# A change to a kernel

A Trainium2 kernel in raw Bass. Each change is traced through the code before it is run; then its result is given, and at the end why.

## The inputs

From the reference program:

~~~python
kernel_name = 'mk_audio_tower_d2_tok_audfeat512_r4_27d2d0'
~~~

The reference program's inputs, by name, type and shape:

~~~text
x: float32 [64, 375, 2]
L0_tok_W: float32 [256, 128]
L0_tok_b: float32 [128]
L0_tok_gamma: float32 [128]
L0_tok_beta: float32 [128]
L0_attn_proxy: float32 [16, 128]
L0_ffn_W_q: float32 [128, 1024]
L0_ffn_keys: float32 [8, 64, 2, 64]
L0_ffn_down_embed: float32 [16384, 128]
L0_ffn_up_embed: float32 [16384, 128]
L1_attn_We1: float32 [512, 128]
L1_attn_be1: float32 [512]
L1_attn_We2: float32 [128, 512]
L1_attn_be2: float32 [128]
L1_attn_Wk1: float32 [512, 128]
L1_attn_bk1: float32 [512]
L1_attn_Wk2: float32 [256, 512]
L1_attn_bk2: float32 [256]
L1_ffn_gate_w: float32 [128, 8]
L1_ffn_gate_b: float32 [8]
L1_ffn_w1: float32 [8, 128, 256]
L1_ffn_b1: float32 [8, 256]
L1_ffn_w2: float32 [8, 256, 128]
L1_ffn_b2: float32 [8, 128]
~~~

## The kernel

This version passes the check below. Parts that the changes do not touch are left out, as marked.

~~~python
from contextlib import ExitStack
import concourse.bass as bass
from concourse import mybir
F32 = mybir.dt.float32
ALU = mybir.AluOpType
ACT = mybir.ActivationFunctionType
AX = mybir.AxisListType
D = 128
CLIPS, PATCHES = 64, 4
BLOCK = 128
TILES = CLIPS * PATCHES // 128
PROXIES = 16
HEADS, KEYS, DKEY, TOPK = 8, 64, 64, 16
GROUPS, GHEADS = 2, 4
SCORED = ((0, 1), (1, 2), (2, 4), (4, 6), (6, 8))
WEIGHED = ((0, 4), (4, 6), (6, 8))
HIDDEN = 512
CH = HIDDEN // 128
EXPERTS, FCH = 8, 2
BIASES_AT = (5, 2)
NORMS = 5
TOK_EPS, LN_EPS = 1e-3, 1e-5
REMOVED = -3.4028234663852886e38
TAKEN = 3.0e38
RECTS = [(i, max(i, 1), TOPK // (i + 1)) for i in (0, 1, 2, 4, 8)]
PAIRS = sum(ni * nj for _, ni, nj in RECTS)
CONST = dict(ident=128, gamma=D, beta=D, causal=128, proxy=PROXIES, beta_col=1)
LATER = dict(clip=128, down=PAIRS, be1=CH, bk1=CH, bk2=2, b1=EXPERTS * FCH, gate=EXPERTS,
             gate_b=EXPERTS, be2=D)
ROWS = dict(up=D, b2=D)
MLPW = dict(we1=HIDDEN, wk1=HIDDEN, we2=CH * D, wk2=CH * 2 * D)
def columns(pack):
    at, out = 0, {}
    for name, width in pack.items():
        out[name] = slice(at, at + width)
        at += width
    return out, at
def build(nc, patches_in, tok_w_in, tok_b_in, const_in, later_in, rows_in, keyw_in, mlpw_in, w1_in, w2_in, out):
    with ExitStack() as ctx:
        def sb(name, shape):
            return ctx.enter_context(nc.sbuf_tensor(name, shape, F32))
        def bank(name):
            return ctx.enter_context(nc.psum_tensor(name, [128, 512], F32))
        def sem(name):
            return ctx.enter_context(nc.semaphore(name))
        def each(name):
            return [sem(f"{name}{t}") for t in range(TILES)]
# ... lines 48 to 133 left out
        busy = ctx.enter_context(nc.sbuf_tensor("busy", [128, 256], mybir.dt.bfloat16))
        chain = [bank(f"chain{t}") for t in range(TILES)]
        wide = [bank(f"wide{i}") for i in range(6)]
        patches_s = [sem(f"patches_in{t}") for t in range(TILES)]
        keyw_s = [sem(f"keyw_in{b}") for b in range(2)]
        tok_w_s, tok_b_s, const_s, later_s, rows_s, mlpw_s, w1_s, w2_s, stored = (
            sem(n) for n in ("tok_w_in", "tok_b_in", "const_in", "later_in", "rows_in", "mlpw_in",
                             "w1_in", "w2_in", "stored"))
        consts_set, busy_set, bias_rows_set = sem("consts_set"), sem("busy_set"), sem("bias_rows_set")
        proxy_mean_done, proxy_c_ready = sem("proxy_mean_done"), sem("proxy_c_ready")
        keymat_done, keymat_ready = sem("keymat_done"), sem("keymat_ready")
        stats_ready, var_ready, lnvar_ready, rstd_ready, h_ready, xn_ready, xt_done, xt_ready = (
            each(n) for n in ("stats_ready", "var_ready", "lnvar_ready", "rstd_ready", "h_ready",
                              "xn_ready", "xt_done", "xt_ready"))
        proj_done, scaled_ready, rstd_diag_ready, h0_t_done, h0_t_ready, h0_centred_ready, rstd_sq_ready = (
            sem(n) for n in ("proj_done", "scaled_ready", "rstd_diag_ready", "h0_t_done", "h0_t_ready",
                             "h0_centred_ready", "rstd_sq_ready"))
        (prods_done, prods_t_done, prod_max, prods_ready, prods_t_ready, mix_ready, mix_sum, mix_inv,
         mix_t_done, mix_t_ready, att_done, att_ready, att_out, total_diag_ready, z_done, z_ready,
         kappa_ready) = (sem(n) for n in (
            "prods_done", "prods_t_done", "prod_max", "prods_ready", "prods_t_ready", "mix_ready", "mix_sum",
            "mix_inv", "mix_t_done", "mix_t_ready", "att_done", "att_ready", "att_out", "total_diag_ready",
            "z_done", "z_ready", "kappa_ready"))
        gelu_t_done, gelu_t_ready = sem("gelu_t_done"), sem("gelu_t_ready")
        (scores_done, down_done, scores_ready, gelu_ready, best8, rest_ready, best16, pairs_ready,
         shifted_ready, expo_ready, pair8, left8_ready, pair16, left16_ready, taken_ready, negbest_ready,
         norm16_ready, inv16_ready, expert_w_done, expert_t_ready, up_done) = (sem(n) for n in (
            "scores_done", "down_done", "scores_ready", "gelu_ready", "best8", "rest_ready",
            "best16", "pairs_ready", "shifted_ready", "expo_ready", "pair8", "left8_ready",
            "pair16", "left16_ready", "taken_ready", "negbest_ready", "norm16_ready", "inv16_ready",
            "expert_w_done", "expert_t_ready", "up_done"))
        chosen_ready = [sem(f"chosen_ready{n}") for n in range(len(WEIGHED))]
        share_ready = [sem(f"share_ready{n}") for n in range(len(WEIGHED))]
        mlp_done = [sem(f"mlp_done{i}") for i in range(3)]
        mlp_ready = [sem(f"mlp_ready{i}") for i in range(3)]
        (key_done, query_done, embs_done, key_ready,
         query_ready, embs_ready, logits_done, logits_ready, logit_max, clip_ready, clip_inv,
         clip_t_done, clip_t_ready, clip_out) = (sem(n) for n in (
            "key_done", "query_done", "embs_done",
            "key_ready", "query_ready", "embs_ready", "logits_done", "logits_ready", "logit_max",
            "clip_ready", "clip_inv", "clip_t_done", "clip_t_ready", "clip_out"))
        (gate_done, gate_ready, gate_sorted, gate_two, gate_neg_ready, gate_left_ready,
         gate_exp_ready, gate_w_ready, gate_sum, gate_inv, gate_t_done, gate_t_ready, b2_done,
         hid_done, hid_ready, expert_done, gate_raw_ready, b2_ready) = (sem(n) for n in (
            "gate_done", "gate_ready", "gate_sorted", "gate_two", "gate_neg_ready",
            "gate_left_ready", "gate_exp_ready", "gate_w_ready", "gate_sum", "gate_inv",
            "gate_t_done", "gate_t_ready", "b2_done", "hid_done", "hid_ready", "expert_done",
            "gate_raw_ready", "b2_ready"))
        acc_ready = each("acc_ready")
        h_bias_ready = sem("h_bias_ready")
        score_bank = [(wide[0], wide[1], wide[4], wide[5], wide[2]),
                      (wide[3], wide[0], wide[1], wide[5], wide[2])]
        fold_bank = [wide[2], wide[3]]
        down_bank = wide[4]
        prods_bank = (wide[4], wide[1])
        proxy_bank = wide[1]
        z_bank = (wide[0], wide[3])
        mlp_bank = [(wide[4], chain[t], wide[5]) for t in range(TILES)]
        hid_bank = (wide[0], wide[1], wide[4])
        expert_bank = [(wide[2], wide[3]) * 3 + (wide[5], wide[2]),
                       (wide[3], wide[5], wide[2], chain[0]) * 2]
        block = ctx.enter_context(nc.Block())
        @block.sync
        def _(sp):
            sp.dma_start(tok_w[:, :, :], tok_w_in).then_inc(tok_w_s, 16)
            sp.wait_ge(bias_rows_set, 1)
            sp.dma_start(bias_rows[0:1, :], tok_b_in).then_inc(tok_b_s, 16)
            sp.dma_start(patches[:, 1, :, :], patches_in[:, 1, :, :]).then_inc(patches_s[1], 16)
            for b in range(2):
                sp.dma_start(keyw[:, b, :, :], keyw_in[:, b, :, :]).then_inc(keyw_s[b], 16)
            sp.dma_start(later[:, :], later_in).then_inc(later_s, 16)
            sp.dma_start(rows[:, :], rows_in).then_inc(rows_s, 16)
            sp.dma_start(mlpw[:, :], mlpw_in).then_inc(mlpw_s, 16)
            sp.dma_start(w1[:, :, :, :], w1_in).then_inc(w1_s, 16)
            sp.dma_start(w2[:, :, :, :], w2_in).then_inc(w2_s, 16)
            for t in range(TILES):
                sp.wait_ge(acc_ready[t], EXPERTS)
                sp.dma_start(out[t * 128:(t + 1) * 128, :], acc[:, t, EXPERTS, :]).then_inc(stored, 16)
            sp.wait_ge(stored, 16 * TILES)
        @block.gpsimd
        def _(pool):
            pool.memset(ones[:, :], 1.0).then_inc(consts_set, 1)
            pool.memset(eps[:, 0:1], TOK_EPS).then_inc(consts_set, 1)
            pool.memset(eps[:, 1:2], LN_EPS).then_inc(consts_set, 1)
            for t in range(TILES):
                pool.memset(gate[:, t, EXPERTS:16], REMOVED).then_inc(consts_set, 1)
            def build_pairs(t, g):
                hs = slice(g * GHEADS, (g + 1) * GHEADS)
                pool.wait_ge(best16, 2 * HEADS * t + 2 * GHEADS * (g + 1))
                at = 0
                for i0, ni, nj in RECTS:
                    shape = [128, GHEADS, ni, nj]
                    pool.tensor_tensor(
                        pairs[:, t, hs, at:at + ni * nj].rearrange("p h (i j) -> p h i j", j=nj),
                        best[:, t, hs, 0, i0:i0 + ni].unsqueeze(3).to_broadcast(shape),
                        best[:, t, hs, 1, 0:nj].unsqueeze(2).to_broadcast(shape),
                        ALU.add).then_inc(pairs_ready, 1)
                    at += ni * nj
                pool.wait_ge(pairs_ready, len(RECTS) * (GROUPS * t + g + 1))
                if g == 0:
                    pool.wait_ge(kappa_ready, t + 1)
                pool.tensor_scalar(negbest[:, t, hs], pairs[:, t, hs, 0], kappa[:, t:t + 1], -1.0,
                                   ALU.mult, ALU.mult).then_inc(negbest_ready, 1)
                pool.tensor_tensor(
                    shifted[:, t, hs, :], pairs[:, t, hs, :],
                    pairs[:, t, hs, 0:1].to_broadcast([128, GHEADS, PAIRS]),
                    ALU.subtract).then_inc(shifted_ready, 1)
            def pair_weights(t):
                h0, h1 = WEIGHED[0]
                hs = slice(h0, h1)
                pool.wait_ge(left16_ready, HEADS * t + h1)
                pool.tensor_scalar(taken[:, t, :, :], left16[:, t, hs, :], REMOVED, None,
                                   ALU.is_equal).then_inc(taken_ready, 1)
                pool.wait_ge(taken_ready, t + 1)
                pool.wait_ge(expo_ready, GROUPS * t + (h1 - 1) // GHEADS + 1)
                pool.tensor_tensor(chosen[:, t, hs, :], taken[:, t, :, :], expo[:, t, hs, :],
                                   ALU.mult).then_inc(chosen_ready[0], 1)
            def divide(t, n):
                hs = slice(*WEIGHED[n])
                pool.wait_ge(chosen_ready[n], t + 1)
                pool.wait_ge(inv16_ready, len(WEIGHED) * t + n + 1)
                pool.tensor_tensor(
                    share[:, t, hs, :], chosen[:, t, hs, :],
                    inv16[:, t, hs].unsqueeze(2).to_broadcast([128, hs.stop - hs.start, PAIRS]),
                    ALU.mult).then_inc(share_ready[n], 1)
            def add_value_bias(t):
                if t == 0:
                    pool.wait_ge(later_s, 16)
                pool.wait_ge(h_ready[t], 3)
                pool.tensor_tensor(h_bias[:, t, :], h[:, t, 2, :], later[:, LC["be2"]],
                                   ALU.add).then_inc(h_bias_ready, 1)
            def centre_h0(t):
                pool.wait_ge(h_ready[t], 1)
                pool.wait_ge(var_ready[t], 2)
                pool.tensor_tensor(h0_centred[:, t, :], h[:, t, 0, :],
                                   mv[:, t, 1, 0:1].to_broadcast([128, D]), ALU.subtract)\
                    .then_inc(h0_centred_ready, 1)
            def spread_total(t):
                if t == 0:
                    pool.wait_ge(const_s, 16)
                pool.wait_ge(mix_sum, t + 1)
                pool.tensor_tensor(total_diag[:, t, :], ident, total[:, t, 0:1].to_broadcast([128, 128]),
                                   ALU.mult).then_inc(total_diag_ready, 1)
            for t in range(TILES):
                centre_h0(t)
            for t in range(TILES):
                spread_total(t)
            for t in range(TILES):
                for g in range(GROUPS):
                    build_pairs(t, g)
                pair_weights(t)
                divide(t, 0)
                divide(t, 1)
                add_value_bias(t)
        @block.tensor
        def _(pe):
            def stay_warm(n, bank=wide[5]):
                for _ in range(n):
                    nc.tensor.matmul(bank[:, 0:256], busy[:, 0:128], busy[:, :],
                                     start=True, stop=True)
            def project(t):
                if t == 0:
                    pe.wait_ge(consts_set, 1)
                    pe.wait_ge(tok_b_s, 16)
                nc.tensor.matmul(chain[t][:, 0:D], ones[:, :], bias_rows[:, :], start=True, stop=False)
                if t == 0:
                    pe.wait_ge(tok_w_s, 16)
                pe.wait_ge(patches_s[t], 16)
                for c in range(2):
                    last = nc.tensor.matmul(chain[t][:, 0:D], patches[:, t, c, :],
                                            tok_w[:, c, :], start=False, stop=(c == 1))
                last.then_inc(proj_done, 1)
            def proxy_mean():
                pe.wait_ge(const_s, 16)
                nc.tensor.matmul(proxy_bank[:, 0:PROXIES], ones[:, :], proxy_t, start=True, stop=True)\
                    .then_inc(proxy_mean_done, 1)
            def turn_h0(t):
                pe.wait_ge(scaled_ready, t + 1)
                pe.wait_ge(rstd_diag_ready, t + 1)
                nc.tensor.matmul(chain[t][:, 128:256], scaled[:, t, :], rstd_diag[:, t, :],
                                 start=True, stop=True).then_inc(h0_t_done, 1)
            def fold_keys(h0, n):
                for hd in range(h0, h0 + n):
                    b, g = hd // GHEADS, hd % GHEADS
                    if g == 0:
                        pe.wait_ge(keyw_s[b], 16)
                    nc.tensor.matmul(fold_bank[b][:, g * 2 * KEYS:(g + 1) * 2 * KEYS],
                                     keyw[:, b, g, 0:D], keyw[:, b, g, D:],
                                     start=True, stop=True).then_inc(keymat_done, 1)
            def turn_x(t, n):
                pe.wait_ge(xn_ready[t], n - 1)
                nc.tensor.transpose(chain[t][:, 128:256], xn[:, t, n - 2, :], ident)\
                    .then_inc(xt_done[t], 1)
            def proxy_products(t):
                pe.wait_ge(h0_t_ready, t + 1)
                if t == 0:
                    pe.wait_ge(proxy_c_ready, 1)
                nc.tensor.matmul(chain[t][:, 256:256 + PROXIES], h0_t[:, t, :], proxy_c[:, :],
                                 start=True, stop=True).then_inc(prods_done, 1)
                nc.tensor.matmul(prods_bank[t][0:PROXIES, 384:512], proxy_c[:, :], h0_t[:, t, :],
                                 start=True, stop=True).then_inc(prods_t_done, 1)
            def turn_mix(t):
                pe.wait_ge(mix_ready, t + 1)
                nc.tensor.transpose(chain[t][0:PROXIES, 0:128], mix[:, t, :], ident)\
                    .then_inc(mix_t_done, 1)
            def proxy_attention(t):
                pe.wait_ge(prods_t_ready, t + 1)
                pe.wait_ge(mix_t_ready, t + 1)
                nc.tensor.matmul(chain[t][:, 128:256], prods_t[:, t, :], mix_t[:, t, :],
                                 start=True, stop=True).then_inc(att_done, 1)
            def residual_t(t):
                pe.wait_ge(h0_centred_ready, t + 1)
                pe.wait_ge(total_diag_ready, t + 1)
                if t == 1:
                    pe.wait_ge(keymat_ready, 2)
                nc.tensor.matmul(z_bank[t][:, 256:384], h0_centred[:, t, :], total_diag[:, t, :],
                                 start=True, stop=False)
            def proxy_output_t(t):
                pe.wait_ge(att_ready, t + 1)
                nc.tensor.matmul(z_bank[t][:, 256:384], h0_centred[:, t, :], att_t[:, t, :],
                                 start=False, stop=True).then_inc(z_done, 1)
            def proxy_output(t):
                nc.tensor.matmul(chain[t][:, 256:384], att_t[:, t, :], h0_centred[:, t, :],
                                 start=True, stop=True).then_inc(att_out, 1)
            def key_scores(t):
                pe.wait_ge(z_ready, t + 1)
                if t == 1:
                    pe.wait_ge(scores_ready, len(SCORED))
                for q, (h0, h1) in enumerate(SCORED):
                    if t == 0:
                        pe.wait_ge(keymat_ready, (h1 - 1) // GHEADS + 1)
                    nc.tensor.matmul(
                        score_bank[t][q][:, 0:(h1 - h0) * 2 * KEYS], z_t[:, t, :],
                        keymat[:, h0:h1, :, :].rearrange("f h a k -> f (h a k)"),
                        start=True, stop=True).then_inc(scores_done, 1)
            def down(t):
                if t == 0:
                    pe.wait_ge(later_s, 16)
                    pe.wait_ge(scores_ready, 3)
                pe.wait_ge(z_ready, t + 1)
                nc.tensor.matmul(down_bank[:, t * 64:t * 64 + PAIRS], z_t[:, t, :], later[:, LC["down"]],
                                 start=True, stop=True).then_inc(down_done, 1)
            def turn_gelu():
                pe.wait_ge(gelu_ready, TILES)
                for t in range(TILES):
                    nc.tensor.transpose(down_bank[0:PAIRS, 128 + t * 128:256 + t * 128], gelu[:, t, :], ident)\
                        .then_inc(gelu_t_done, 1)
            def sum_heads(t, n):
                h0, h1 = WEIGHED[n]
                pe.wait_ge(share_ready[n], t + 1)
                for hd in range(h0, h1):
                    last = nc.tensor.matmul(chain[t][0:PAIRS, 0:128], share[:, t, hd, :], ident,
                                            start=(hd == 0), stop=(hd == HEADS - 1))
                if h1 == HEADS:
                    last.then_inc(expert_w_done, 1)
            def expert_up(t):
                pe.wait_ge(expert_t_ready, t + 1)
                if t == 0:
                    pe.wait_ge(rows_s, 16)
                nc.tensor.matmul(chain[t][:, 256:384], expert_t[:, t, :], rows[0:PAIRS, RC["up"]],
                                 start=True, stop=True).then_inc(up_done, 1)
            def mlp_hidden(t):
                pe.wait_ge(xt_ready[t], 1)
                if t == 0:
                    pe.wait_ge(mlpw_s, 16)
                else:
                    pe.wait_ge(hid_ready, 3)
                for i in range(3):
                    units = ((0, 1), (2, 3), (0, 1, 2, 3))[i]
                    for c, u in enumerate(units):
                        last = nc.tensor.matmul(mlp_bank[t][i][:, c * 128:(c + 1) * 128],
                                                (wk1_t, we1_t)[i // 2][:, u * 128:(u + 1) * 128],
                                                xt[:, t, 0, :], start=True, stop=True)
                    last.then_inc(mlp_done[i], 1)
            def keys_queries(t):
                for half, done in enumerate((key_done, query_done)):
                    for c in range(CH):
                        if c % 2 == 0:
                            pe.wait_ge(mlp_ready[c // 2], 2 * (t + 1))
# ... lines 413 to 416 left out
            def values(t, c0, c1):
                if c0 == 0:
                    pe.wait_ge(mlp_ready[2], CH * (t + 1))
                for c in range(c0, c1):
                    last = nc.tensor.matmul(mlp_bank[t][2][:, 0:D], he[:, t, c, :], we2_t[:, c, :],
                                            start=(c == 0), stop=(c == CH - 1))
                if c1 == CH:
                    last.then_inc(embs_done, 1)
            def clip_logits(t):
                pe.wait_ge(key_ready, t + 1)
                pe.wait_ge(query_ready, t + 1)
                nc.tensor.matmul(chain[t][:, 0:128], kq[:, t, 1, :], kq[:, t, 0, :],
                                 start=True, stop=True).then_inc(logits_done, 1)
            def turn_clip(t):
                pe.wait_ge(clip_ready, t + 1)
                nc.tensor.transpose(chain[t][:, 128:256], clip_p[:, t, :], ident)\
                    .then_inc(clip_t_done, 1)
            def clip_output(t):
                pe.wait_ge(clip_t_ready, t + 1)
                pe.wait_ge(embs_ready, t + 1)
                nc.tensor.matmul(chain[t][:, 256:384], clip_t[:, t, :], embs[:, t, :],
                                 start=True, stop=True).then_inc(clip_out, 1)
            def gate_logits(t):
                pe.wait_ge(xt_ready[t], 2)
                nc.tensor.matmul(chain[t][:, 0:EXPERTS], xt[:, t, 1, :], later[:, LC["gate"]],
                                 start=True, stop=True).then_inc(gate_done, 1)
            def expert_hidden(t, e):
                n = EXPERTS * t + e
                if n == 0:
                    pe.wait_ge(w1_s, 16)
                if n >= len(hid_bank):
                    pe.wait_ge(hid_ready, n - len(hid_bank) + 1)
                for f in range(FCH):
                    last = nc.tensor.matmul(hid_bank[n % len(hid_bank)][:, f * 128:(f + 1) * 128],
                                            w1[:, e, f, :], xt[:, t, 1, :], start=True, stop=True)
                last.then_inc(hid_done, 1)
            def expert_output(t, e):
                if t == 0 and e == 0:
                    pe.wait_ge(w2_s, 16)
                to = expert_bank[t][e]
                before = [(p, b) for p in range(t + 1) for b in range(e if p == t else EXPERTS)
                          if expert_bank[p][b] is to]
                if before:
                    pe.wait_ge(acc_ready[before[-1][0]], before[-1][1] + 1)
                elif t == 1:
                    pe.wait_ge(b2_ready, 1)
                pe.wait_ge(hid_ready, EXPERTS * t + e + 1)
                for f in range(FCH):
                    last = nc.tensor.matmul(to[:, 0:D], hid[:, t, e, f, :],
                                            w2[:, e, f, :], start=(f == 0), stop=(f == FCH - 1))
                last.then_inc(expert_done, 1)
            def turn_gate(t):
                pe.wait_ge(gate_w_ready, t + 1)
                nc.tensor.transpose(chain[t][0:EXPERTS, 0:128], gate_w[:, t, :], ident)\
                    .then_inc(gate_t_done, 1)
            def gate_bias(t):
                pe.wait_ge(gate_t_ready, t + 1)
                nc.tensor.matmul(chain[t][:, 384:512], gate_t[:, t, :], rows[0:EXPERTS, RC["b2"]],
                                 start=True, stop=True).then_inc(b2_done, 1)
            pe.wait_ge(busy_set, 1)
            stay_warm(11)
            project(0)
            project(1)
            proxy_mean()
            stay_warm(6)
            turn_h0(0)
            fold_keys(0, 2)
            proxy_products(0)
            turn_h0(1)
            fold_keys(2, 2)
            turn_mix(0)
            proxy_products(1)
            proxy_attention(0)
            residual_t(0)
            fold_keys(4, 2)
            proxy_output_t(0)
            proxy_output(0)
            turn_mix(1)
            fold_keys(6, 2)
            key_scores(0)
            proxy_attention(1)
            residual_t(1)
            proxy_output_t(1)
            proxy_output(1)
            down(0)
            down(1)
            key_scores(1)
            turn_gelu()
            pe.wait_ge(scores_ready, len(SCORED) * TILES)
            pe.wait_ge(best16, 12)
            stay_warm(30, wide[3])
            sum_heads(0, 0)
            sum_heads(0, 1)
            sum_heads(0, 2)
            stay_warm(3, wide[3])
            expert_up(0)
            stay_warm(21, wide[3])
            turn_x(0, 2)
            stay_warm(3, wide[3])
            mlp_hidden(0)
            keys_queries(0)
            values(0, 0, 2)
            clip_logits(0)
            values(0, 2, CH)
            stay_warm(4, wide[3])
            turn_clip(0)
            stay_warm(3, wide[3])
            clip_output(0)
            stay_warm(9, wide[3])
            sum_heads(1, 0)
            turn_x(0, 3)
            sum_heads(1, 1)
            sum_heads(1, 2)
            gate_logits(0)
            expert_hidden(0, 0)
            expert_up(1)
            expert_hidden(0, 1)
            expert_hidden(0, 2)
            expert_output(0, 0)
            expert_output(0, 1)
            expert_hidden(0, 3)
            turn_x(1, 2)
            expert_output(0, 2)
            mlp_hidden(1)
            keys_queries(1)
            expert_output(0, 3)
            expert_hidden(0, 4)
# ... lines 544 to 570 left out
        def _(act):
            act.dma_start(patches[:, 0, :, :], patches_in[:, 0, :, :]).then_inc(patches_s[0], 16)
            act.dma_start(const[:, :], const_in).then_inc(const_s, 16)
            nc.scalar.preload_act_table_set("natural_log_exp_and_others")
            def inverse_std(t, n):
                act.wait_ge(var_ready[t], n + 1)
                e = 0 if n == 0 else 1
                nc.scalar.activation(lnvar[:, t, n:n + 1], mv[:, t, n, 1:2], ACT.Ln,
                                     bias=eps[:, e:e + 1]).then_inc(lnvar_ready[t], 1)
                act.wait_ge(lnvar_ready[t], n + 1)
                nc.scalar.activation(rstd[:, t, n:n + 1], lnvar[:, t, n:n + 1], ACT.Exp,
                                     scale=-0.5).then_inc(rstd_ready[t], 1)
            def spread_rstd(t):
                if t == 0:
                    act.wait_ge(const_s, 16)
                act.wait_ge(rstd_ready[t], 1)
                nc.scalar.activation(rstd_diag[:, t, :], ident, ACT.Copy, scale=rstd[:, t, 0:1])\
                    .then_inc(rstd_diag_ready, 1)
            def keep_h0_t(t):
                act.wait_ge(h0_t_done, t + 1)
                nc.scalar.activation(h0_t[:, t, :], chain[t][:, 128:256], ACT.Identity, bias=beta_col)\
                    .then_inc(h0_t_ready, 1)
            def square_rstd(t):
                act.wait_ge(lnvar_ready[t], 2)
                nc.scalar.activation(rstd_sq[:, t:t + 1], lnvar[:, t, 1:2], ACT.Exp, scale=-1.0)\
                    .then_inc(rstd_sq_ready, 1)
            def keep_z_t(t):
                act.wait_ge(z_done, t + 1)
                nc.scalar.activation(z_t[:, t, :], z_bank[t][:, 256:384], ACT.Copy).then_inc(z_ready, 1)
            def token_scale(t):
                act.wait_ge(mix_inv, t + 1)
                act.wait_ge(rstd_ready[t], 3)
                nc.scalar.activation(kappa[:, t:t + 1], rstd[:, t, 2:3], ACT.Copy, scale=inv[:, t, 0:1])\
                    .then_inc(kappa_ready, 1)
            def keep_xt(t, n):
                act.wait_ge(xt_done[t], n - 1)
                nc.scalar.activation(xt[:, t, n - 2, :], chain[t][:, 128:256], ACT.Copy)\
                    .then_inc(xt_ready[t], 1)
            def proxy_softmax(t):
                act.wait_ge(prods_ready, t + 1)
                act.wait_ge(rstd_ready[t], 2)
                nc.scalar.activation(mix[:, t, :], prods[:, t, :], ACT.Exp, scale=rstd[:, t, 1:2])\
                    .then_inc(mix_ready, 1)
            def keep_keymat(b):
                act.wait_ge(keymat_done, GHEADS * (b + 1))
                nc.scalar.activation(
                    keymat[:, b * GHEADS:(b + 1) * GHEADS, :, :].rearrange("f h a k -> f (h a k)"),
                    fold_bank[b][:, :], ACT.Copy).then_inc(keymat_ready, 1)
            def keep_scores(t, q):
                h0, h1 = SCORED[q]
                act.wait_ge(scores_done, len(SCORED) * t + q + 1)
                nc.scalar.activation(
                    scores[:, t, h0:h1, :, :].rearrange("p h a k -> p (h a k)"),
                    score_bank[t][q][:, 0:(h1 - h0) * 2 * KEYS], ACT.Copy).then_inc(scores_ready, 1)
            def expert_gelu(t):
                act.wait_ge(down_done, TILES)
                act.wait_ge(kappa_ready, t + 1)
                nc.scalar.activation(gelu[:, t, :], down_bank[:, t * 64:t * 64 + PAIRS], ACT.Gelu,
                                     scale=kappa[:, t:t + 1]).then_inc(gelu_ready, 1)
            def keep_gelu_t():
                act.wait_ge(gelu_t_done, TILES)
                nc.scalar.activation(gelu_t[:, :, :].rearrange("p t n -> p (t n)"),
                                     down_bank[0:PAIRS, 128:384], ACT.Copy).then_inc(gelu_t_ready, 1)
            def pair_exp(t, g):
                act.wait_ge(shifted_ready, GROUPS * t + g + 1)
                hs = slice(g * GHEADS, (g + 1) * GHEADS)
                nc.scalar.activation(expo[:, t, hs, :], shifted[:, t, hs, :], ACT.Exp,
                                     scale=kappa[:, t:t + 1])\
                    .then_inc(expo_ready, 1)
            def weight_sums(t, h0, h1):
                act.wait_ge(negbest_ready, GROUPS * t + (h1 - 1) // GHEADS + 1)
                for hd in range(h0, h1):
                    act.wait_ge(pair16, HEADS * t + hd + 1)
                    nc.scalar.activation(top_exp[:, t, hd, :], pair_top[:, t, hd, :], ACT.Exp,
                                         bias=negbest[:, t, hd:hd + 1], scale=kappa[:, t:t + 1],
                                         accum_out=norm16[:, t, hd:hd + 1])\
                        .then_inc(norm16_ready, 1)
            def mlp_relu(t, i):
                to, bias = ((hk, bk1), (he, be1))[i // 2]
                act.wait_ge(mlp_done[i], t + 1)
                for c, u in enumerate(((0, 1), (2, 3), (0, 1, 2, 3))[i]):
                    nc.scalar.activation(to[:, t, u, :], mlp_bank[t][i][:, c * 128:(c + 1) * 128],
                                         ACT.Relu, bias=bias[:, u:u + 1]).then_inc(mlp_ready[i], 1)
            def keep_keys(t):
                act.wait_ge(key_done, t + 1)
                nc.scalar.activation(kq[:, t, 0, :], mlp_bank[t][0][:, 0:128], ACT.Identity,
                                     bias=bk2[:, 0:1]).then_inc(key_ready, 1)
            def keep_queries(t):
                act.wait_ge(query_done, t + 1)
                nc.scalar.activation(kq[:, t, 1, :], mlp_bank[t][1][:, 0:128], ACT.Identity,
                                     bias=bk2[:, 1:2]).then_inc(query_ready, 1)
            def keep_embs(t):
                act.wait_ge(embs_done, t + 1)
                nc.scalar.activation(embs[:, t, :], mlp_bank[t][2][:, 0:D], ACT.Copy)\
                    .then_inc(embs_ready, 1)
            def clip_softmax(t):
                act.wait_ge(logit_max, t + 1)
                nc.scalar.activation(clip_p[:, t, :], logits[:, t, :], ACT.Exp,
                                     bias=negmax[:, t, 1:2], accum_out=total[:, t, 1:2])\
                    .then_inc(clip_ready, 1)
            def keep_clip_t(t):
                act.wait_ge(clip_t_done, t + 1)
                nc.scalar.activation(clip_t[:, t, :], chain[t][:, 128:256], ACT.Copy)\
                    .then_inc(clip_t_ready, 1)
            def gate_softmax(t):
                act.wait_ge(gate_neg_ready, t + 1)
                nc.scalar.activation(gate_exp[:, t, :], gate[:, t, 0:EXPERTS], ACT.Exp,
                                     bias=gate_neg[:, t:t + 1]).then_inc(gate_exp_ready, 1)
            def keep_gate_t(t):
                act.wait_ge(gate_t_done, t + 1)
                nc.scalar.activation(gate_t[:, t, :], chain[t][0:EXPERTS, 0:128], ACT.Copy)\
                    .then_inc(gate_t_ready, 1)
            def expert_relu(t, e):
                n = EXPERTS * t + e
                act.wait_ge(hid_done, n + 1)
                for f in range(FCH):
                    unit = e * FCH + f
                    last = nc.scalar.activation(
                        hid[:, t, e, f, :], hid_bank[n % len(hid_bank)][:, f * 128:(f + 1) * 128],
                        ACT.Relu, bias=b1[:, unit:unit + 1])
                last.then_inc(hid_ready, 1)
            act.wait_ge(consts_set, 3)
            inverse_std(0, 0)
            spread_rstd(0)
            inverse_std(1, 0)
            keep_h0_t(0)
            inverse_std(0, 1)
            spread_rstd(1)
            proxy_softmax(0)
            square_rstd(0)
            keep_h0_t(1)
            inverse_std(1, 1)
            keep_keymat(0)
            square_rstd(1)
            keep_z_t(0)
            proxy_softmax(1)
            keep_scores(0, 0)
            keep_scores(0, 1)
            keep_keymat(1)
            inverse_std(0, 2)
            token_scale(0)
            keep_scores(0, 2)
            keep_z_t(1)
            for q in range(3, len(SCORED)):
                keep_scores(0, q)
            inverse_std(1, 2)
            token_scale(1)
            for t in range(TILES):
                expert_gelu(t)
            nc.scalar.preload_act_table_set("natural_log_exp_and_others")
            for q in range(len(SCORED)):
                keep_scores(1, q)
            keep_gelu_t()
            pair_exp(0, 0)
            pair_exp(0, 1)
            weight_sums(0, 0, HEADS)
            inverse_std(0, 3)
            keep_xt(0, 2)
            for i in range(3):
                mlp_relu(0, i)
            keep_keys(0)
            pair_exp(1, 0)
            keep_queries(0)
            pair_exp(1, 1)
            weight_sums(1, 0, 3)
            clip_softmax(0)
            keep_embs(0)
            keep_clip_t(0)
            weight_sums(1, 3, 6)
            inverse_std(0, 4)
            weight_sums(1, 6, HEADS)
            keep_xt(0, 3)
            expert_relu(0, 0)
            gate_softmax(0)
            expert_relu(0, 1)
            inverse_std(1, 3)
            expert_relu(0, 2)
            keep_xt(1, 2)
            expert_relu(0, 3)
            mlp_relu(1, 0)
            mlp_relu(1, 2)
            keep_keys(1)
            keep_queries(1)
            expert_relu(0, 4)
            keep_gate_t(0)
            clip_softmax(1)
            keep_embs(1)
            keep_clip_t(1)
            expert_relu(0, 5)
            expert_relu(0, 6)
            inverse_std(1, 4)
            expert_relu(0, 7)
            keep_xt(1, 3)
# ... lines 764 to 770 left out
        def _(dve):
            dve.memset(busy[:, :], 1.0).then_inc(busy_set, 1)
            dve.memset(bias_rows[:, :], 0.0).then_inc(bias_rows_set, 1)
            def moments(t, n, src):
                nc.vector.bn_stats(stats[:, t, n, :], src).then_inc(stats_ready[t], 1)
                variance(t, n)
            def h_stats(t, n):
                dve.wait_ge(h_ready[t], n)
                nc.vector.bn_stats(stats[:, t, n, :], h[:, t, n - 1, :]).then_inc(stats_ready[t], 1)
            def variance(t, n):
                dve.wait_ge(stats_ready[t], n + 1)
                nc.vector.bn_aggr(mv[:, t, n, :], stats[:, t, n, :]).then_inc(var_ready[t], 1)
            def normalize(t, n):
                dve.wait_ge(rstd_ready[t], n + 1)
                nc.vector.tensor_scalar(xn[:, t, n - 3, :], h[:, t, n - 1, :], mv[:, t, n, 0:1],
                                        rstd[:, t, n:n + 1], ALU.subtract, ALU.mult)\
                    .then_inc(xn_ready[t], 1)
            def token_norm(t):
                dve.wait_ge(proj_done, t + 1)
                moments(t, 0, chain[t][:, 0:D])
            def token_centre(t):
                if t == 0:
                    dve.wait_ge(const_s, 16)
                dve.wait_ge(var_ready[t], 1)
                nc.vector.scalar_tensor_tensor(scaled[:, t, :], chain[t][:, 0:D], mv[:, t, 0, 0:1],
                                               gamma, ALU.subtract, ALU.mult)\
                    .then_inc(scaled_ready, 1)
            def token_out(t):
                dve.wait_ge(scaled_ready, t + 1)
                dve.wait_ge(rstd_ready[t], 1)
                nc.vector.scalar_tensor_tensor(h[:, t, 0, :], scaled[:, t, :], rstd[:, t, 0:1],
                                               beta, ALU.mult, ALU.add).then_inc(h_ready[t], 1)
            def centre_proxy():
                dve.wait_ge(proxy_mean_done, 1)
                nc.vector.scalar_tensor_tensor(proxy_c[:, :], proxy_bank[:, 0:PROXIES], -1.0 / D, proxy_t,
                                               ALU.mult, ALU.add).then_inc(proxy_c_ready, 1)
            def h_moments(t, n):
                h_stats(t, n)
                variance(t, n)
            def proxy_max(t):
                dve.wait_ge(prods_done, t + 1)
                nc.vector.tensor_reduce(negmax[:, t, 0:1], chain[t][:, 256:256 + PROXIES],
                                        axis=AX.X, op=ALU.max, negate=True).then_inc(prod_max, 1)
            def shift_prods(t):
                dve.wait_ge(prod_max, t + 1)
                nc.vector.tensor_scalar(prods[:, t, :], chain[t][:, 256:256 + PROXIES], negmax[:, t, 0:1],
                                        PROXIES ** -0.5, ALU.add, ALU.mult).then_inc(prods_ready, 1)
            def keep_prods_t(t):
                dve.wait_ge(prods_t_done, t + 1)
                nc.vector.tensor_copy(prods_t[:, t, :], prods_bank[t][0:PROXIES, 384:512])\
                    .then_inc(prods_t_ready, 1)
            def mix_total(t):
                dve.wait_ge(mix_ready, t + 1)
                nc.vector.tensor_reduce(total[:, t, 0:1], mix[:, t, :], axis=AX.X, op=ALU.add)\
                    .then_inc(mix_sum, 1)
            def mix_inverse(t):
                dve.wait_ge(mix_sum, t + 1)
                nc.vector.reciprocal(inv[:, t, 0:1], total[:, t, 0:1]).then_inc(mix_inv, 1)
            def keep_mix_t(t):
                dve.wait_ge(mix_t_done, t + 1)
                nc.vector.tensor_copy(mix_t[:, t, :], chain[t][0:PROXIES, 0:128])\
                    .then_inc(mix_t_ready, 1)
            def mask_attention(t):
                dve.wait_ge(att_done, t + 1)
                dve.wait_ge(rstd_sq_ready, t + 1)
                nc.vector.scalar_tensor_tensor(att_t[:, t, :], chain[t][:, 128:256], rstd_sq[:, t:t + 1],
                                               causal, ALU.mult, ALU.mult).then_inc(att_ready, 1)
            def add_attention(t):
                dve.wait_ge(att_out, t + 1)
                dve.wait_ge(mix_inv, t + 1)
                nc.vector.scalar_tensor_tensor(h[:, t, 1, :], chain[t][:, 256:384], inv[:, t, 0:1],
                                               h[:, t, 0, :], ALU.mult, ALU.add)\
                    .then_inc(h_ready[t], 1)
            def first_keys(t, hd):
                dve.wait_ge(scores_ready, len(SCORED) * t + sum(h0 <= hd for h0, _ in SCORED))
                for a in range(2):
                    nc.vector.max(best[:, t, hd, a, 0:8], scores[:, t, hd, a, :]).then_inc(best8, 1)
            def strike_keys(t, hd):
                for a in range(2):
                    dve.wait_ge(best8, 2 * HEADS * t + 2 * hd + a + 1)
                    nc.vector.match_replace(rest[:, t, hd, a, :], best[:, t, hd, a, 0:8],
                                            scores[:, t, hd, a, :], REMOVED).then_inc(rest_ready, 1)
            def last_keys(t, hd):
                for a in range(2):
                    dve.wait_ge(rest_ready, 2 * HEADS * t + 2 * hd + a + 1)
                    nc.vector.max(best[:, t, hd, a, 8:16], rest[:, t, hd, a, :]).then_inc(best16, 1)
            def best_keys(t, hd):
                first_keys(t, hd)
                strike_keys(t, hd)
                last_keys(t, hd)
# ... lines 861 to 878 left out
            def best_pairs(t, h0):
                first_pairs(t, h0)
                last_pairs(t, h0)
# ... lines 882 to 889 left out
            def weight_inverse(t, n):
                h0, h1 = WEIGHED[n]
                dve.wait_ge(norm16_ready, HEADS * t + h1)
                nc.vector.reciprocal(inv16[:, t, h0:h1], norm16[:, t, h0:h1]).then_inc(inv16_ready, 1)
# ... lines 894 to 901 left out
            def expert_mix(t):
                dve.wait_ge(expert_w_done, t + 1)
                if t == 0:
                    dve.wait_ge(gelu_t_ready, 1)
                nc.vector.tensor_tensor(expert_t[:, t, :], chain[t][0:PAIRS, 0:128], gelu_t[:, t, :],
                                        ALU.mult).then_inc(expert_t_ready, 1)
            def add_experts(t):
                dve.wait_ge(up_done, t + 1)
                nc.vector.tensor_tensor(h[:, t, 2, :], chain[t][:, 256:384], h[:, t, 1, :], ALU.add)\
                    .then_inc(h_ready[t], 1)
            def mlp_relu():
                dve.wait_ge(mlp_done[1], 2)
                for c, u in enumerate((2, 3)):
                    nc.vector.tensor_scalar(hk[:, 1, u, :], mlp_bank[1][1][:, c * 128:(c + 1) * 128],
                                            bk1[:, u:u + 1], 0.0, ALU.add, ALU.max)\
                        .then_inc(mlp_ready[1], 1)
            def clip_max(t):
                dve.wait_ge(logits_done, t + 1)
                nc.vector.tensor_tensor(logits[:, t, :], chain[t][:, 0:128], other_clip, ALU.add)\
                    .then_inc(logits_ready, 1)
                dve.wait_ge(logits_ready, t + 1)
                nc.vector.tensor_reduce(negmax[:, t, 1:2], logits[:, t, :], axis=AX.X, op=ALU.max,
                                        negate=True).then_inc(logit_max, 1)
            def clip_inverse(t):
                dve.wait_ge(clip_ready, t + 1)
                nc.vector.reciprocal(inv[:, t, 1:2], total[:, t, 1:2]).then_inc(clip_inv, 1)
            def add_clip(t):
                dve.wait_ge(clip_out, t + 1)
                dve.wait_ge(clip_inv, t + 1)
                dve.wait_ge(h_bias_ready, t + 1)
                nc.vector.scalar_tensor_tensor(h[:, t, 3, :], chain[t][:, 256:384], inv[:, t, 1:2],
                                               h_bias[:, t, :], ALU.mult, ALU.add)\
                    .then_inc(h_ready[t], 1)
            def gate_copy(t):
                dve.wait_ge(gate_done, t + 1)
                nc.vector.tensor_tensor(gate[:, t, 0:EXPERTS], chain[t][:, 0:EXPERTS],
                                        later[:, LC["gate_b"]], ALU.add)\
                    .then_inc(gate_ready, 1)
            def gate_order(t):
                dve.wait_ge(gate_ready, t + 1)
                nc.vector.max(gate_top[:, t, :], gate[:, t, :]).then_inc(gate_sorted, 1)
            def gate_strike(t):
                dve.wait_ge(gate_sorted, t + 1)
                nc.vector.tensor_scalar(gate_neg[:, t:t + 1], gate_top[:, t, 0:1], -1.0, None,
                                        ALU.mult).then_inc(gate_neg_ready, 1)
                nc.vector.memset(gate_top[:, t, 2:8], REMOVED).then_inc(gate_two, 1)
            def gate_mark(t):
                dve.wait_ge(gate_two, t + 1)
                nc.vector.match_replace(gate_left[:, t, :], gate_top[:, t, :], gate[:, t, :], TAKEN)\
                    .then_inc(gate_left_ready, 1)
                dve.wait_ge(gate_left_ready, t + 1)
                dve.wait_ge(gate_exp_ready, t + 1)
                nc.vector.scalar_tensor_tensor(gate_raw[:, t, :], gate_left[:, t, 0:EXPERTS], TAKEN,
                                               gate_exp[:, t, :], ALU.is_equal, ALU.mult)\
                    .then_inc(gate_raw_ready, 1)
            def gate_total(t):
                dve.wait_ge(gate_raw_ready, t + 1)
                nc.vector.tensor_reduce(total[:, t, 2:3], gate_raw[:, t, :], axis=AX.X, op=ALU.add)\
                    .then_inc(gate_sum, 1)
            def gate_inverse(t):
                dve.wait_ge(gate_sum, t + 1)
                nc.vector.reciprocal(inv[:, t, 2:3], total[:, t, 2:3]).then_inc(gate_inv, 1)
            def gate_scale(t):
                dve.wait_ge(gate_inv, t + 1)
                nc.vector.tensor_scalar(gate_w[:, t, :], gate_raw[:, t, :], inv[:, t, 2:3], None,
                                        ALU.mult).then_inc(gate_w_ready, 1)
            def add_expert(t, e):
                dve.wait_ge(expert_done, EXPERTS * t + e + 1)
                before = acc[:, t, e, :]
                if e == 0:
                    dve.wait_ge(gate_w_ready, t + 1)
                    before = h[:, t, 3, :]
                elif e == BIASES_AT[t]:
                    dve.wait_ge(b2_ready, t + 1)
                    before = acc[:, t, 0, :]
                else:
                    dve.wait_ge(acc_ready[t], e)
                nc.vector.scalar_tensor_tensor(acc[:, t, e + 1, :], expert_bank[t][e][:, 0:D],
                                               gate_w[:, t, e:e + 1], before, ALU.mult, ALU.add)\
                    .then_inc(acc_ready[t], 1)
            def add_biases(t):
                dve.wait_ge(b2_done, t + 1)
                dve.wait_ge(acc_ready[t], BIASES_AT[t])
                nc.vector.tensor_tensor(acc[:, t, 0, :], chain[t][:, 384:512],
                                        acc[:, t, BIASES_AT[t], :],
                                        ALU.add).then_inc(b2_ready, 1)
            token_norm(0)
            token_centre(0)
            token_norm(1)
            centre_proxy()
            token_out(0)
            token_centre(1)
            h_moments(0, 1)
            token_out(1)
            proxy_max(0)
            h_moments(1, 1)
            shift_prods(0)
            keep_prods_t(0)
            mix_total(0)
            keep_mix_t(0)
            mix_inverse(0)
            proxy_max(1)
            shift_prods(1)
            keep_prods_t(1)
            mask_attention(0)
            mix_total(1)
            keep_mix_t(1)
            mix_inverse(1)
            add_attention(0)
            h_stats(0, 2)
            variance(0, 2)
            best_keys(0, 0)
            mask_attention(1)
            add_attention(1)
            h_stats(1, 2)
            variance(1, 2)
            best_keys(0, 1)
            best_keys(0, 2)
            for hd in range(3, HEADS):
                best_keys(0, hd)
            best_pairs(0, 0)
            best_pairs(0, 2)
            best_pairs(0, 4)
            first_pairs(0, 6)
            weight_inverse(0, 0)
            pair_weights(0, 1)
            last_pairs(0, 6)
            weight_inverse(0, 1)
            pair_weights(0, 2)
            first_keys(1, 0)
            weight_inverse(0, 2)
            strike_keys(1, 0)
            divide(0, 2)
            last_keys(1, 0)
            best_keys(1, 1)
            expert_mix(0)
            best_keys(1, 2)
            add_experts(0)
            first_keys(1, 3)
            h_stats(0, 3)
            strike_keys(1, 3)
            variance(0, 3)
            last_keys(1, 3)
            first_keys(1, 4)
            normalize(0, 3)
            strike_keys(1, 4)
            last_keys(1, 4)
            for hd in range(5, HEADS):
                best_keys(1, hd)
            best_pairs(1, 0)
            best_pairs(1, 2)
            first_pairs(1, 4)
            clip_max(0)
            last_pairs(1, 4)
            clip_inverse(0)
            pair_weights(1, 1)
            first_pairs(1, 6)
            add_clip(0)
            weight_inverse(1, 0)
            h_stats(0, 4)
            variance(0, 4)
            last_pairs(1, 6)
            weight_inverse(1, 1)
            pair_weights(1, 2)
# ... lines 1066 to 1107 left out
def kernel(**inputs):
# ... lines 1109 to 1112 left out
    def pack(layout, parts, height=128):
        where, width = columns(layout)
        out = np.zeros((height, width), np.float32)
        for name, part in parts.items():
            out[:part.shape[0], where[name]] = part
        return out
    def by_column(v):
        return v.reshape(-1, 128).T
# ... lines 1121 to 1162 left out
    args = [nc.dram_tensor(f"{n}_dram", v.shape, mybir.dt.from_np(v.dtype), kind="ExternalInput").ap()
            for n, v in arrays.items()]
    out = nc.dram_tensor("out_dram", (CLIPS, PATCHES, D), F32, kind="ExternalOutput").ap()
# ... lines 1166 to 1169 left out
~~~

## The check

Each version is built for the chip and then run in the instruction-level simulator with its race detector on. The run must end, and the outputs must be finite and agree with the reference within bounds. A version can fail by a data race, a semaphore race, a deadlock, NaN or inf, wrong values, a read of memory that it has not written, or a refusal by the build. The simulator fills memory that was never written with NaN and refuses most reads of bytes that still belong to an earlier tile.

## Change 1, to the kernel above

~~~diff
--- before.py
+++ after.py
@@ -185,7 +185,7 @@
                       (wide[3], wide[0], wide[1], wide[5], wide[2])]
         fold_bank = [wide[2], wide[3]]
         down_bank = wide[4]
-        prods_bank = (wide[4], wide[1])
+        prods_bank = (wide[4], wide[5])
         proxy_bank = wide[1]
         z_bank = (wide[0], wide[3])
         mlp_bank = [(wide[4], chain[t], wide[5]) for t in range(TILES)]
@@ -276,7 +276,6 @@
                                    ALU.mult).then_inc(total_diag_ready, 1)
             for t in range(TILES):
                 centre_h0(t)
-            for t in range(TILES):
                 spread_total(t)
             for t in range(TILES):
                 for g in range(GROUPS):
@@ -362,6 +361,9 @@
                 for q, (h0, h1) in enumerate(SCORED):
                     if t == 0:
                         pe.wait_ge(keymat_ready, (h1 - 1) // GHEADS + 1)
+                        for other in range(TILES):
+                            if score_bank[t][q] is prods_bank[other]:
+                                pe.wait_ge(prods_t_ready, other + 1)
                     nc.tensor.matmul(
                         score_bank[t][q][:, 0:(h1 - h0) * 2 * KEYS], z_t[:, t, :],
                         keymat[:, h0:h1, :, :].rearrange("f h a k -> f (h a k)"),
@@ -476,24 +478,23 @@
             pe.wait_ge(busy_set, 1)
             stay_warm(11)
             project(0)
+            proxy_mean()
             project(1)
-            proxy_mean()
-            stay_warm(6)
             turn_h0(0)
-            fold_keys(0, 2)
+            fold_keys(0, 1)
             proxy_products(0)
+            fold_keys(1, 3)
+            turn_mix(0)
             turn_h0(1)
-            fold_keys(2, 2)
-            turn_mix(0)
-            proxy_products(1)
             proxy_attention(0)
             residual_t(0)
             fold_keys(4, 2)
+            proxy_products(1)
             proxy_output_t(0)
+            fold_keys(6, 2)
+            turn_mix(1)
+            key_scores(0)
             proxy_output(0)
-            turn_mix(1)
-            fold_keys(6, 2)
-            key_scores(0)
             proxy_attention(1)
             residual_t(1)
             proxy_output_t(1)
@@ -692,27 +693,27 @@
             act.wait_ge(consts_set, 3)
             inverse_std(0, 0)
             spread_rstd(0)
-            inverse_std(1, 0)
             keep_h0_t(0)
             inverse_std(0, 1)
+            inverse_std(1, 0)
+            proxy_softmax(0)
             spread_rstd(1)
-            proxy_softmax(0)
             square_rstd(0)
+            keep_keymat(0)
             keep_h0_t(1)
             inverse_std(1, 1)
-            keep_keymat(0)
             square_rstd(1)
             keep_z_t(0)
             proxy_softmax(1)
             keep_scores(0, 0)
             keep_scores(0, 1)
             keep_keymat(1)
+            keep_scores(0, 2)
             inverse_std(0, 2)
             token_scale(0)
-            keep_scores(0, 2)
-            keep_z_t(1)
             for q in range(3, len(SCORED)):
                 keep_scores(0, q)
+            keep_z_t(1)
             inverse_std(1, 2)
             token_scale(1)
             for t in range(TILES):
@@ -987,35 +988,35 @@
                                         ALU.add).then_inc(b2_ready, 1)
             token_norm(0)
             token_centre(0)
-            token_norm(1)
             centre_proxy()
             token_out(0)
+            h_moments(0, 1)
+            token_norm(1)
             token_centre(1)
-            h_moments(0, 1)
-            token_out(1)
             proxy_max(0)
-            h_moments(1, 1)
             shift_prods(0)
             keep_prods_t(0)
             mix_total(0)
+            token_out(1)
             keep_mix_t(0)
             mix_inverse(0)
+            h_moments(1, 1)
+            mask_attention(0)
             proxy_max(1)
             shift_prods(1)
             keep_prods_t(1)
-            mask_attention(0)
             mix_total(1)
             keep_mix_t(1)
             mix_inverse(1)
+            best_keys(0, 0)
+            mask_attention(1)
             add_attention(0)
             h_stats(0, 2)
             variance(0, 2)
-            best_keys(0, 0)
-            mask_attention(1)
+            best_keys(0, 1)
             add_attention(1)
             h_stats(1, 2)
             variance(1, 2)
-            best_keys(0, 1)
             best_keys(0, 2)
             for hd in range(3, HEADS):
                 best_keys(0, hd)
~~~

### Trace

1. Hunks in order.
   - `prods_bank[1]` moves from `wide[1]` to `wide[5]`.
   - Pool merges two loops, giving `centre_h0(0), spread_total(0), centre_h0(1), spread_total(1)`.
   - `key_scores(0)` gains waits on `prods_t_ready`.
   - PE: `proxy_mean` goes before `project(1)`; `stay_warm(6)` is dropped; the folds split 1+3+2+2; `turn_h0(1)`, `proxy_products(1)` and `proxy_output(0)` come later.
   - Act reorders `inverse_std(1,0)`, `keep_keymat(0)`, `keep_scores(0,2)` and `keep_z_t(1)`.
   - DVE interleaves tile 1 later and puts `best_keys(0,0)` before `mask_attention(1)`.

2. Does `wide[5]` collide? Its earlier writer is `stay_warm(11)`, also on PE and never read. `proxy_products(1)` writes `[0:16, 384:512]`, and `keep_prods_t(1)` reads it after `prods_t_done` 2. The next writer is `score_bank[0][3]`. For q=3 the identity test matches `other`=1, so PE waits for `prods_t_ready` 2. For q=2, `wide[4]` matches `other`=0 and the wait is 1. For q=0, 1 and 4 nothing matches. Each value counts in-order DVE increments on completed reads, so the bank conflict described in the Trainium skill's PSUM page cannot arise here.

3. Who guards `wide[1]` at q=1? `proxy_mean` wrote it and `centre_proxy` read it. PE waited for `proxy_c_ready` 1 in `proxy_products(0)`, so that read is over.

4. The other score banks. `wide[0]` at q=0 held z columns 256:384; `z_ready` 1 follows Act's read. `wide[2]` at q=4 held folds 0 to 3; `keymat_ready` 2 covers it. For q=0, 1, 2 the keymat wait is 1, and for q=3, 4 it is 2.

5. Does any matmul break the open z group? `residual_t(0)` starts in `wide[0]`. Then folds 4 and 5 use `wide[3]`, `proxy_products(1)` uses `chain[1]` and `wide[5]`, and `proxy_output_t(0)` closes the group. No start lands in `wide[0]` between, so the partial sum survives.

6. `chain[0]`: `turn_h0(0)` waits for `scaled_ready`; `proxy_products(0)` for `h0_t_ready` 1; `turn_mix(0)` for `mix_ready` 1, which follows `shift_prods(0)`; `proxy_attention(0)` for `mix_t_ready` 1. The delayed `proxy_output(0)` has no wait of its own. PE already passed `att_ready` 1, so `att_t` is written and `mask_attention(0)` has finished reading. The next writer, `sum_heads(0,0)`, needs shares that derive from `best16` after `add_attention(0)`.

7. `chain[1]`: `turn_h0(1)` needs `scaled_ready` 2, `proxy_products(1)` needs `h0_t_ready` 2, `turn_mix(1)` needs `mix_ready` 2, `proxy_attention(1)` needs `mix_t_ready` 2, and `proxy_output(1)` comes after `att_ready` 2. Every reader is covered.

8. Can the first stage deadlock? DVE reaches `h_moments(0,1)` with `rstd_ready[0]` 1 from Act's first call. Act's `keep_h0_t(0)` needs `turn_h0(0)`, which precedes all new blockers. `inverse_std(0,1)` gets `var_ready[0]` 2, and `inverse_std(1,0)` gets `var_ready[1]` 1 from `token_norm(1)`. `proxy_softmax(0)` needs `shift_prods(0)`, which DVE issues before `token_out(1)`. No loop.

9. Middle stage. Act's `keep_keymat(0)` needs `keymat_done` 4, from `fold_keys(0,1)` and `fold_keys(1,3)`, ahead of `turn_mix(0)`. `keep_h0_t(1)` needs `turn_h0(1)`, whose inputs are DVE's `token_centre(1)` and Act's `spread_rstd(1)`, both earlier. `inverse_std(1,1)` needs `h_moments(1,1)`, behind only `token_out(1)`, `keep_mix_t(0)` and `mix_inverse(0)`. DVE's `mask_attention(0)` needs `att_done` 1 and `rstd_sq_ready` 1, both issued before PE or Act needs tile 1 products.

10. Pool: `spread_total(0)` needs `mix_sum` 1 and is now ahead of `centre_h0(1)`, which needs `var_ready[1]` 2. `residual_t(0)` needs counts 1 and 1 only; `residual_t(1)` needs 2 and 2. Both are met.

11. Could `best_keys(0,0)` block `mask_attention(1)` in a circle? It needs `scores_ready` 1. `keep_scores(0,0)` follows `proxy_softmax(1)`, whose `prods_ready` 2 is earlier on DVE. PE's `turn_mix(1)` and q=0 need nothing behind `best_keys(0,0)`. `keep_mix_t(1)` comes before it as well.

12. Act's `inverse_std(0,2)` needs `var_ready[0]` 3, behind `mask_attention(1)`, which needs `att_done` 2. PE reaches that after all five score matmuls. Their waits are `keymat_ready` 2 (Act passed it), `z_ready` 1 and `prods_t_ready` 2, with none on an Act step behind `inverse_std`. `keep_z_t(1)` comes later, yet `down(0)` needs only `scores_ready` 3 and `z_ready` 1. `down(1)` and `key_scores(1)` wait for `z_ready` 2. `best_keys(0,1)` needs `scores_ready` 2. All proceed.

13. Bodies of `divide`, `first_pairs`, `last_pairs` and `pair_weights` are partly left out; their calls did not move. Weighing the whole: no fault was found. The riskiest new access is q=3 overwriting `wide[5]` against `keep_prods_t(1)`, closed by `pe.wait_ge(prods_t_ready, other + 1)`. The forecast is a pass.

Verdict before the run: it passes the check (chance of passing: 93 in 100).

### Result

The version passed the check.

## Why change 1 passed

A near version failed with a data race:

~~~text
PsumBankConflict: PSUM bank conflict (core 0): PE WRITE(wide1) and the earlier DVE READ(wide1) both use PSUM bank 3, partitions 0-31, and nothing orders them: the earlier instruction is DVE instruction #25 and engine PE is only synchronized with DVE instructions through #24.
Prior Instruction I-859 : DVE TensorCopy wait:S[prods_t_done]>=2 out=[dt.float32@prods_t_set+128:[[256, 16], [1, 128]]] in=[dt.float32@wide1_set+384:[[512, 16], [1, 128]]]  update:S[prods_t_ready]++1
[cut]
~~~

From that version to this one:

~~~diff
--- before.py
+++ after.py
@@ -186,5 +186,5 @@
         fold_bank = [wide[2], wide[3]]
         down_bank = wide[4]
-        prods_bank = (wide[4], wide[1])
+        prods_bank = (wide[4], wide[5])
         proxy_bank = wide[1]
         z_bank = (wide[0], wide[3])
@@ -277,5 +277,4 @@
             for t in range(TILES):
                 centre_h0(t)
-            for t in range(TILES):
                 spread_total(t)
             for t in range(TILES):
@@ -363,4 +362,7 @@
                     if t == 0:
                         pe.wait_ge(keymat_ready, (h1 - 1) // GHEADS + 1)
+                        for other in range(TILES):
+                            if score_bank[t][q] is prods_bank[other]:
+                                pe.wait_ge(prods_t_ready, other + 1)
                     nc.tensor.matmul(
                         score_bank[t][q][:, 0:(h1 - h0) * 2 * KEYS], z_t[:, t, :],
~~~

The place most easily broken is the overwrite of the bank that `keep_prods_t(1)` reads. The starting kernel issued `mask_attention(0)` after `keep_prods_t(1)` on DVE. PE's wait for `att_ready` 1 in `proxy_output_t(0)` therefore covered that read before `key_scores(0)`. Change 1 moves `mask_attention(0)` ahead of `proxy_max(1)`, so this cover is gone.

In the near version `prods_bank[1]` and `score_bank[0][1]` are both `wide[1]`. Counting DVE's instructions from 1, the two memsets included, makes `shift_prods(1)` #24 and `keep_prods_t(1)` #25. PE's latest DVE knowledge comes through `mix_ready` 2 in `turn_mix(1)`, hence "only synchronized with DVE instructions through #24". The q=1 score matmul then conflicts with the TensorCopy named in the message.

In this version the bank is `wide[5]`, reused first at q=3, where `pe.wait_ge(prods_t_ready, other + 1)` waits for 2, the increment of that copy. The bank change alone would not order the pair, since `keymat_ready` 2 also reaches back only to `shift_prods(1)`; that variant is not run. The rule, one ordered access per bank and quadrant between engines, comes from the message and the Trainium skill's PSUM page; the order itself comes from the code. The Pool loop merge plays no part in the conflict.

On a chip. No chip run of this version is shown, and a pass in the simulator leaves that open.

The trace in hindsight. The forecast was right, by the right cause. Step 2 decided it: q=3 matches `other`=1 and waits for 2, q=2 waits for 1. It did not note that moving `mask_attention(0)` removed the older protection.

Step 9 is false in "behind only `token_out(1)`, `keep_mix_t(0)` and `mix_inverse(0)`": `mix_total(0)`, which waits for `mix_ready` 1, also stands ahead. Act issues `proxy_softmax(0)` before `inverse_std(1,1)`, so no cycle results.

Step 1 is false where it says that the change puts `best_keys(0,0)` before `mask_attention(1)`: that order already held in the starting kernel. What changed is that both calls now come before `add_attention(0)`. Step 12 says that `down(0)` needs only `scores_ready` 3 and `z_ready` 1, but it also waits for `later_s` 16, a load that depends on none of these steps.

The pass settles the deadlock doubts of steps 8 to 12 for the simulator. Step 13 names bodies partly left out; their calls did not move.

To carry over. When a call is moved earlier on one engine, check which reads its semaphore used to cover for another engine's PSUM overwrite. Then find the wait that now counts the last such read.
